# A change to a kernel

A Trainium2 kernel in raw Bass. Each change is traced through the code before it is run; then its result is given, and at the end why.

## The inputs

From the reference program:

~~~python
kernel_name = 'mk_seq_preln_d1_jaxref_r4_b1bb38'
~~~

The reference program's inputs, by name, type and shape:

~~~text
L0_attn_q_x: float32 [4, 2048, 256]
L0_attn_ln1_w: float32 [256]
L0_attn_ln1_b: float32 [256]
L0_attn_wq: float32 [256, 256]
L0_attn_bq: float32 [256]
L0_attn_wk: float32 [256, 256]
L0_attn_bk: float32 [256]
L0_attn_wv: float32 [256, 256]
L0_attn_bv: float32 [256]
L0_attn_wo: float32 [256, 256]
L0_attn_bo: float32 [256]
L0_attn_ln2_w: float32 [256]
L0_attn_ln2_b: float32 [256]
L0_attn_fc_w: float32 [256, 1024]
L0_attn_fc_b: float32 [1024]
L0_attn_proj_w: float32 [1024, 256]
L0_attn_proj_b: float32 [256]
L0_ffn_gate_w: float32 [8, 256]
L0_ffn_gate_b: float32 [8]
L0_ffn_expert_w: float32 [8, 256, 256]
L0_ffn_expert_b: float32 [8, 256]
~~~

## The kernel

This version passes the check below. Parts that the changes do not touch are left out, as marked.

~~~python
import numpy as np
from contextlib import ExitStack
import concourse.bass as bass
from concourse import mybir
BATCH, SEQ, D = 4, 2048, 256
H, HD = 16, 16
MLP = 4 * D
E = 8
TOP = 2
P = 128
NC = D // P
NM = MLP // P
T = 512
SUB = T // P
TILES = BATCH * SEQ // T
PER_BATCH = SEQ // T
RING = 4
XRING = 4
X2RING = 2
SLOTS = 4
NQ = 4
QT = T // NQ
TB = 4
TA = 2 * TB
GG = QT // TA
RG = 4
ROUNDS = GG // RG
K_PARTS, Q_PARTS = (0, 1, 0), (0, 0, 1)
KP = HD * len(K_PARTS)
TERMS = tuple(zip(K_PARTS, Q_PARTS))
EPS = 1e-5
DEN_EPS = 1e-6
LAG = {"L": 0, "DS": 0, "D1": 0, "X": 0, "D2": 0, "QK": 1, "VL": 1, "VT": 1, "B0": 1, "B9": 1, "Y": 2, "N": 2, "A2": 2, "R": 2,
       "H": 2, "J7": 3, "JA": 3, "XS": 4, "J2": 4, "Z": 4, "E": 4, "F1": 7, "F3": 7, "FX": 7, "XL": 7, "F2": 7}
FULL = ["L", "XS", "M1", "J2", "Y", "M2", "DS", "M3", "Z", "D1", "M4", "VL", "XL", "QK", "X", "E", "J7", "F1", "N", "D2", "A2", "F3",
        "FX", "R", "VT", "F2", "B0", "H", "B9", "JA"]
HEAD = ["L", "XS", "M1", "J2", "Y", "M2", "DS", "M3", "Z", "D1", "M4", "VL", "XL", "QK", "E", "X", "J7", "G", "N", "D2", "F1", "A2",
        "F3", "FX", "R", "VT", "F2", "B0", "H", "B9", "JA"]
def of_round(r):
    return "BC" if r[0] == "M" else r[0], int(r[1]) - 1
def rounds(name):
    out = {}
    for r in range(ROUNDS):
        c, b = {
            "pq_full0": (1, 0), "pq_free0": (1, 0), "pq_full1": (1, 0), "pq_free1": (1, 0), "rest_ready": (2, 0),
            "pt_free0": (0, r % 2 == 0), "pt_free1": (0, r % 2 == 1), "am_used": (0, 1),
            "ps_full0": (0, 2 * (r < ROUNDS - 1)), "ps_free0": (0, 2 * (r < ROUNDS - 1)),
            "ps_full1": (0, 2 * (r < ROUNDS - 1)), "ps_free1": (0, 2 * (r < ROUNDS - 1)),
            "nd_out": (0, 16 * (r == ROUNDS - 1)), "num_in": (0, 48 * (r == ROUNDS - 1)),
        }[name]
        out.update({f"B{r + 1}": int(b), f"C{r + 1}": c, f"M{r + 1}": int(b) + c})
    return out
INC = {
    "pt_full0": {"P": 1, "X": 1, "D2": 1, "VT": 1, "H": 1, "F2": 1, "G": 1},
    "pt_free0": {"P": 1, "X": 1, "D2": 1, "VT": 1, "H": 1, "F2": 1, "G": 1, **rounds("pt_free0")},
    "pt_full1": {"X": 1, "D2": 1, "VT": 1, "H": 1, "F2": 1},
    "pt_free1": {"X": 1, "D2": 1, "VT": 1, "H": 1, "F2": 1, **rounds("pt_free1")},
    "pq_full0": {"D2": 1, "F1": 1, "F3": 1, **rounds("pq_full0")},
    "pq_free0": {"D2": 1, "F1": 1, "F3": 1, **rounds("pq_free0")},
    "pq_full1": {"D2": 1, "F1": 1, "F3": 1, **rounds("pq_full1")},
    "pq_free1": {"D2": 1, "F1": 1, "F3": 1, **rounds("pq_free1")},
    "am_used": rounds("am_used"),
    "ps_full0": {"B0": 1, "B9": 1, "D2": 1, "A2": 1, "E": 1, "VT": 1, **rounds("ps_full0")},
    "ps_free0": {"B0": 1, "B9": 1, "D2": 1, "A2": 1, "E": 1, "VT": 1, **rounds("ps_free0")},
    "ps_full1": {"B0": 1, "B9": 1, "D2": 1, "A2": 1, "E": 1, "VT": 1, **rounds("ps_full1")},
    "ps_free1": {"B0": 1, "B9": 1, "D2": 1, "A2": 1, "E": 1, "VT": 1, **rounds("ps_free1")},
    "pj_full0": {"J7": 1}, "pj_free0": {"JA": 1}, "pj_full1": {"J7": 1}, "pj_free1": {"JA": 1},
    "x_in": {"L": 16},
    "x2_out": {"XS": 16}, "x2_in": {"XL": 16},
    "var_ready": {"DS": 1, "A2": 1}, "rstd_ready": {"DS": 1, "A2": 1},
    "varz_ready": {"J2": 1}, "rstdz_ready": {"J2": 1},
    "xhat_ready": {"D1": 1},
    "f_ready": {"D2": 2 * NC}, "hi_ready": {"D2": 2 * NC}, "lo_ready": {"D2": 2 * NC},
    "q_out": {"D2": 32}, "k_out": {"D2": 32}, "v_out": {"D2": 16},
    "q_in": {"QK": 96}, "k_in": {"QK": 96}, "v_in": {"VL": 16 * NQ},
    "nd_out": rounds("nd_out"), "num_in": rounds("num_in"),
    "attnT_ready": {"N": 1},
# ... lines 78 to 89 left out
class Place:
    def __init__(self, stage, i, base, rates):
        self.stage, self.i, self.base, self.rates = stage, i, base, rates
        self.t = i - LAG[stage] if stage in LAG else None
    def at(self, name, more=0):
        value = self.base.get(name, 0) + more
        for index, rate in self.rates:
            if rate.get(name, 0):
                value = index * rate[name] + value
        return value
def total(stages):
    out = {}
    for name, by in INC.items():
        out[name] = sum(by.get(s, 0) for s in stages)
    return out
def plus(a, b, times=1):
    return {k: a.get(k, 0) + times * b.get(k, 0) for k in INC}
def walk(eng, run):
    base = total(["P"])
    def stages(names, i, rates):
        nonlocal base
        for s in names:
            run(Place(s, i, base, rates))
            base = plus(base, total([s]))
    def loop(lo, hi, names):
        nonlocal base
        rate = total(names)
        at = base
        with eng.Fori(0, hi - lo) as k:
            stages(names, k + lo, [(k, rate)])
        base = plus(at, rate, hi - lo)
    first = ["L", "DS", "D1", "X", "D2"]
    second = ["QK", "VL", "VT", "B0", "B9"]
    late = ["XS", "J2", "Z", "E"]
    last = ["XL", "F1", "F3", "FX", "F2"]
    def without(names, *out):
        return [s for s in names if s not in out]
    stages(["L", "DS", "D1", "X", "D2"], 0, [])
    stages(["L", "DS", "D1", "VL", "QK", "X", "D2", "WS", "VT", "B0", "B9"], 1, [])
    stages([s.replace("M", "B") for s in without(FULL, "J7", "JA", *late, *last)], 2, [])
    stages(without(FULL, *late, *last), 3, [])
    loop(4, 7, without(FULL, *last))
    at, rate, head = base, total(FULL), total(HEAD)
    epoch = plus(head, rate, PER_BATCH - 1)
    with eng.Fori(0, 2) as e:
        stages(HEAD, e * PER_BATCH + 7, [(e, epoch)])
        with eng.Fori(0, PER_BATCH - 1) as k:
            stages(FULL, e * PER_BATCH + k + 8, [(e, epoch), (k, rate)])
# ... lines 138 to 144 left out
def build(nc, x, wqkv, wo, fcw, pjw, gw, ew, eb, cols, rows, ident_d, mask_d, out):
    f32 = mybir.dt.float32
    f32r = mybir.dt.float32r
    ALU = mybir.AluOpType
    ACT = mybir.ActivationFunctionType
    AX = mybir.AxisListType.X
    ctx = ExitStack()
    with ctx:
        def sb(name, shape, dt=f32):
            return ctx.enter_context(nc.sbuf_tensor(name, shape, dt))
        def sem(name):
            return ctx.enter_context(nc.semaphore(name))
        w_qkv = sb("w_qkv", [P, 3, NC, D])
# ... lines 158 to 163 left out
        NCOL = 4 * NC + 3 * NC + NM
        col = sb("col", [P, NCOL])
        ln1w, ln1b, ln2w, ln2b = (col[:, NC * n:NC * (n + 1)] for n in range(4))
        b_qkv = col[:, 8:8 + 3 * NC]
        b_fc = col[:, 8 + 3 * NC:8 + 3 * NC + NM]
        row = sb("row", [P, 2 * D + 2 * E])
        ident = sb("ident", [P, P])
        mask = sb("mask", [P, P])
        mhalf = sb("mhalf", [P, 2 * SUB])
        x_sb = sb("x_sb", [P, XRING, SUB, D])
# ... lines 174 to 176 left out
        w_fc32 = zT[:, 2:4].rearrange("p r c t -> p (r c t)").rearrange("p (c m) -> p c m", c=NC)
# ... lines 178 to 204 left out
        vb = sb("vb", [P, NQ * GG, 2 * HD])
# ... lines 206 to 209 left out
        vd = ot
# ... lines 211 to 223 left out
        choice_i = ctx.enter_context(nc.sbuf_tensor("choice_i", [P, 4], mybir.dt.int32))
        pt = [ctx.enter_context(nc.psum_tensor(f"pt{n}", [P, 512], f32)) for n in range(2)]
        pq = [ctx.enter_context(nc.psum_tensor(f"pq{n}", [P, 512], f32)) for n in range(2)]
        ps = [ctx.enter_context(nc.psum_tensor(f"ps{n}", [P, 512], f32)) for n in range(2)]
        pj = [ctx.enter_context(nc.psum_tensor(f"pj{n}", [P, 512], f32)) for n in range(2)]
        qk_dram = [nc.dram_tensor(f"scratch_{n}", (2, 2, 2, D, QT), f32, kind="Internal").ap() for n in "qk"]
        x2_dram = nc.dram_tensor("scratch_x2", (TILES, P, SUB, D), f32, kind="Internal").ap()
        v_dram = nc.dram_tensor("scratch_v", (D, T), f32, kind="Internal").ap()
        nd_dram = nc.dram_tensor("scratch_nd", (NQ, 2 * HD, H, QT), f32, kind="Internal").ap()
        S = {name: sem(name) for name in INC}
        w_in = [sem(f"w_in{n}") for n in range(9)]
        fold_done = sem("fold_done")
        const_done = sem("const_done")
        split_done = sem("split_done")
        x_t = x.rearrange("(n s p) d -> n p s d", s=SUB, p=P)
        out_t = out.rearrange("(n s p) d -> n p s d", s=SUB, p=P)
        block = ctx.enter_context(nc.Block())
        held = sem("held")
        def waiter(eng, own=False):
            def wait(name, value):
                if not isinstance(value, int) or value > 0:
                    eng.wait_ge(S[name], value)
                    if own and not isinstance(value, int):
                        eng.sem_inc(held, 1)
            return wait
        def qk_bank(j):
            return (ps[j], f"ps_full{j}") if j < NC else (pt[j - NC], f"pt_full{j - NC}")
        def vt_bank(u):
            return (pt[u], f"pt_full{u}") if u < 2 else (ps[u - 2], f"ps_full{u - 2}")
        def more_chosen(eng):
            return eng.value_load(choice_i[0:1, TOP:TOP + 1], min_val=0, max_val=1)
        @block.sync
        def _(sp):
            wait = waiter(sp, own=True)
            for n, (dst, src) in enumerate([
                (ident[:, :], ident_d), (col[:, :], cols), (w_qkv[:, :, :, :], wqkv), (row[:, :], rows),
                (mask[:, :], mask_d), (w_fc32, fcw), (w_o32, wo), (w_pj32, pjw),
                (w_g[:, :, :], gw),
            ]):
                sp.dma_start(dst, src).then_inc(w_in[n], 16)
            def run(p):
                at = p.at
                if p.stage == "L":
                    for u in range(2):
                        wait(f"pj_free{u}", at(f"pj_free{u}"))
                    sp.dma_start(x_sb[:, p.t % XRING], x_t[p.t]).then_inc(S["x_in"], 16)
                if p.stage == "XS":
                    for u in range(2):
                        wait(f"pj_free{u}", at(f"pj_free{u}"))
                    sp.dma_start(x2_dram[p.t], x2_sb[:, p.t % X2RING]).then_inc(S["x2_out"], 16)
                if p.stage == "XL":
                    wait("x2_out", at("x2_out"))
                    wait("out_stored", at("out_stored"))
                    sp.dma_start(out_sb[:, :, :], x2_dram[p.t]).then_inc(S["x2_in"], 16)
                if p.stage == "D2":
                    for n, c in enumerate("qk"):
# ... lines 280 to 283 left out
                                         hidden[:, NC * n + m].bitcast(f32).rearrange("p w (f t) -> p (w f) t", f=NQ)
                                         ).then_inc(S[f"{c}_out"], 16)
                if p.stage == "VL":
                    wait("v_out", at("v_out"))
                    wait("nd_out", at("nd_out"))
                    if isinstance(p.t, int) and p.t == 0:
                        sp.wait_ge(const_done, 4)
                    for j in range(NQ):
                        src = v_dram.rearrange("(h d) (j t) -> j d h t", d=HD, j=NQ)
                        sp.dma_start(vd[32 * j:32 * j + HD], src[j]).then_inc(S["v_in"], 16)
                if p.stage == "QK":
                    for b in range(2):
                        wait(f"ps_full{b}", at(f"ps_full{b}"))
                    for n, c, dst, parts in ((0, "q", qd, Q_PARTS), (1, "k", kd, K_PARTS)):
                        wait(f"{c}_out", at(f"{c}_out"))
                        for hf in range(2):
                            for r, w in enumerate(parts):
                                lo = 64 * hf + HD * r
                                sp.dma_start(dst[lo:lo + HD].bitcast(f32),
                                             qk_dram[n][w, hf].rearrange("q (d h) t -> d q (h t)", h=H)
                                             ).then_inc(S[f"{c}_in"], 16)
                if p.stage in ("B4", "M4"):
                    wait("pt_free0", at("pt_free0"))
                    wait("pt_free1", at("pt_free1", 1))
                    sp.dma_start(nd_dram.rearrange("j e h t -> (j e) (h t)"), ot[:, :, :].rearrange("p h t -> p (h t)")
                                 ).then_inc(S["nd_out"], 16)
                    wait("attnT_ready", at("attnT_ready"))
                    wait("nd_out", at("nd_out", 16))
                    for c, dst in ((0, num[:, 0]), (1, num[:, 1]), (2, den)):
                        src = nd_dram[:, P // H * c:P // H * (c + 1)].rearrange("j e h t -> (e h) j t")
                        sp.dma_start(dst.rearrange("p (j t) -> p j t", j=NQ), src).then_inc(S["num_in"], 16)
                if p.stage == "FX":
                    wait("choice_ready", at("choice_ready"))
                    more = more_chosen(sp)
                    with sp.If(more > 0):
                        with sp.Fori(0, E) as e:
                            sp.wait_ge(S["x_sum"], at("x_sum", 2 * e))
                            sp.sem_inc(held, 1)
                            sp.dma_start(w_x, ew[:, e]).then_inc(S["xw_in"], 16)
                            sp.dma_start(b_e[:, TOP], eb[:, e]).then_inc(S["xw_in"], 16)
                    with sp.Else():
                        sp.sem_inc(S["xw_in"], 32 * E)
                if p.stage == "F2":
                    for u in range(2):
                        wait(f"pt_free{u}", at(f"pt_free{u}", 1))
                    sp.dma_start(out_t[p.t], out_sb[:, :, :]).then_inc(S["out_stored"], 16)
            walk(sp, run)
            sp.wait_ge(S["out_stored"], 16 * (TILES + 1))
        @block.gpsimd
        def _(pool):
            wait = waiter(pool)
            nc.gpsimd.memset(mhalf[:, :], -0.5).then_inc(const_done, 1)
            nc.gpsimd.memset(vd[:, :, :], 0.0).then_inc(const_done, 1)
            nc.gpsimd.memset(vb[:, :, :], 1.0).then_inc(const_done, 1)
            nc.gpsimd.memset(held_act[:, :], 0.0).then_inc(const_done, 1)
            nc.gpsimd.memset(zero[:, :], 0.0).then_inc(const_done, 1)
            for j in range(NQ):
                nc.gpsimd.memset(den_eps[32 * j:32 * (j + 1)], DEN_EPS).then_inc(const_done, 1)
                pool.wait_ge(const_done, 6 + 2 * j)
                nc.gpsimd.memset(den_eps[32 * j:32 * j + HD], 0.0).then_inc(const_done, 1)
            pool.wait_ge(const_done, 5 + 2 * NQ)
            pool.wait_ge(w_in[3], 16)
            pool.sem_inc(S["s_ready"], 1)
            pool.sem_inc(S["acc_ready"], 1)
            pool.sem_inc(S["out_stored"], 16)
            for name in ("x_mm", "x_ge", "x_sum"):
                pool.sem_inc(S[name], 1)
            pool.sem_inc(S["xw_in"], 16)
            pool.sem_inc(S["chosen_in"], 16)
            def rows_of(lo):
                return row[:, lo:lo + D].unsqueeze(1).broadcast_to([P, SUB, D])
            def run(p):
                at = p.at
                if p.stage == "DS":
                    wait("var_ready", at("var_ready", 1))
                    nc.gpsimd.tensor_tensor(rs1[:, p.t % RING], var2[:, :, :],
                                            mhalf[:, :].rearrange("p (a s) -> p a s", a=2), ALU.pow).then_inc(S["rstd_ready"], 1)
                if p.stage == "Y":
                    wait("y_ready", at("y_ready", 1))
                    nc.gpsimd.tensor_tensor(x1[:, :, :], x1[:, :, :], rows_of(0), ALU.add).then_inc(S["yb_ready"], 1)
                    slot = x_sb[:, p.t % XRING]
                    nc.gpsimd.tensor_tensor(slot, slot, rows_of(D), ALU.add).then_inc(S["pool_chain"], 1)
                if p.stage == "A2":
                    slot = x_sb[:, p.t % XRING]
                    wait("var_ready", at("var_ready", 1))
                    nc.gpsimd.tensor_tensor(rs[:, :], var2[:, 0], mhalf[:, 0:SUB], ALU.pow).then_inc(S["rstd_ready"], 1)
                    for b in range(2):
                        wait(f"ps_free{b}", at(f"ps_free{b}", 1))
                    wait("pool_chain", at("pool_chain"))
                    pool.sem_inc(held, 1)
                    nc.gpsimd.tensor_tensor(slot, slot, x1[:, :, :], ALU.add).then_inc(S["s_ready"], 1)
                if p.stage == "J2":
                    wait("varz_ready", at("varz_ready", 1))
                    nc.gpsimd.tensor_tensor(rsz[:, :], varz[:, :], mhalf[:, 0:SUB], ALU.pow).then_inc(S["rstdz_ready"], 1)
            walk(pool, run)
        @block.scalar
        def _(act):
            wait = waiter(act)
            act.wait_ge(fold_done, 1)
            act.wait_ge(const_done, 5 + 2 * NQ)
            def run(p):
                at = p.at
                if p.stage == "X":
                    wait("rest_ready", at("rest_ready"))
                    wait("acc_ready", at("acc_ready"))
                    for c in range(NC):
                        wait(f"pt_full{c}", at(f"pt_full{c}", 1))
                        nc.scalar.activation(xhT[:, c], pt[c][:, :], ACT.Identity).then_inc(S[f"pt_free{c}"], 1)
                if p.stage == "D2":
                    nc.scalar.activation(held_act[:, 1:2], held_act[:, 0:1], ACT.Exp)
                    wait("acc_ready", at("acc_ready"))
                    wait("v_out", at("v_out"))
                    for m in range(NC):
                        wait(f"pq_full{m}", at(f"pq_full{m}", 1))
                        nc.scalar.activation(feat_v[:, m], pq[m][:, :], ACT.Identity,
                                             bias=b_qkv[:, 2 * NC + m:2 * NC + m + 1]).then_inc(S[f"pq_free{m}"], 1)
                    wait("v_in", at("v_in"))
                    for m in range(NC):
                        wait(f"pq_free{m}", at(f"pq_free{m}", 1))
                    act.dma_start(v_dram.rearrange("(c p) t -> p c t", p=P), feat_v[:, :, :]).then_inc(S["v_out"], 16)
                    wait("am_used", at("am_used"))
                    def rounded(j):
                        wait("f_ready", at("f_ready", j + 1))
                        src = (fq, fk)[j // NC][:, j % NC]
                        nc.scalar.activation(hidden[:, j, 0], src, ACT.Identity).then_inc(S["hi_ready"], 1)
                    for j in range(2 * NC):
                        bank, full = qk_bank(j)
                        wait(full, at(full, 1))
                        wait("f_ready", at("f_ready", max(j - 1, 0)))
                        nc.scalar.activation(expb[:, j % 2], bank[:, :], ACT.Exp, bias=b_qkv[:, j:j + 1])
                        nc.scalar.activation(relub[:, j % 2], bank[:, :], ACT.Relu,
                                             bias=b_qkv[:, j:j + 1]).then_inc(S[full.replace("full", "free")], 1)
                        if j:
                            rounded(j - 1)
                    rounded(2 * NC - 1)
                if p.stage == "VT":
                    for u in range(4):
                        bank, full = vt_bank(u)
                        wait(full, at(full, 1))
                        src = bank[:, :].rearrange("p (g j e) -> p j g e", g=4, j=NQ)[:, :, :, 0:HD]
                        dst = vb[:, :, :].rearrange("p (j g) e -> p j g e", j=NQ)[:, :, 4 * u:4 * u + 4, 0:HD]
                        nc.scalar.activation(dst, src, ACT.Identity).then_inc(S[full.replace("full", "free")], 1)
                if p.stage == "H":
                    for c in range(NC):
                        wait(f"pt_full{c}", at(f"pt_full{c}", 1))
                        nc.scalar.activation(hT[:, 0, c], pt[c][:, :], ACT.Identity).then_inc(S["h_round"], 1)
                if p.stage[0] in "BCM" and p.stage not in ("B0", "B9"):
                    parts, r = of_round(p.stage)
                    for u in range(2):
                        if "C" in parts:
                            m = 2 * r + u
                            wait(f"pq_full{u}", at(f"pq_full{u}", 1))
                            if m == 0:
                                wait("acc_ready", at("acc_ready"))
                                wait("q_out", at("q_out"))
                                wait("k_out", at("k_out"))
                            wait("rest_ready", at("rest_ready", u - 1 if r else 0))
                            nc.scalar.activation(gelub[:, u], pq[u][:, :], ACT.Gelu, bias=b_fc[:, m:m + 1])
                            nc.scalar.activation(hidden[:, m % SLOTS, 0], pq[u][:, :], ACT.Gelu,
                                                 bias=b_fc[:, m:m + 1]).then_inc(S[f"pq_free{u}"], 1)
                        if "B" in parts and u == 0:
                            wait("am_used", at("am_used", 1))
                            dst = ot[:, :, :].rearrange("p h (a g) -> p g (h a)", g=GG)
                            src = pt[r % 2][:, :].rearrange("p (g a) -> p g a", g=RG)
                            nc.scalar.activation(dst[:, RG * r:RG * (r + 1)], src, ACT.Identity,
                                                 bias=den_eps[:, :]).then_inc(S[f"pt_free{r % 2}"], 1)
                if p.stage == "E":
                    for c in range(NC):
                        wait(f"ps_full{c}", at(f"ps_full{c}", 1))
                        nc.scalar.activation(zT[:, p.t % RING, c], ps[c][:, :], ACT.Identity,
                                             accum_out=pooled[:, c, bass.ds(p.t % RING, 1)]).then_inc(S[f"ps_free{c}"], 1)
# ... lines 455 to 484 left out
                                act.wait_ge(S["x_mm"], at("x_mm", 2 * e + m + 1))
                                nc.scalar.activation(ge[:, m], pq[m][:, :], ACT.Gelu,
                                                     bias=b_e[:, TOP, m:m + 1]).then_inc(S["x_ge"], 1)
                    with act.Else():
                        act.sem_inc(S["x_ge"], 2 * E)
            walk(act, run)
        @block.vector
        def _(dve):
            wait = waiter(dve)
            dve.wait_ge(w_in[1], 16)
            dve.wait_ge(S["pt_full0"], 1)
            nc.vector.tensor_tensor(col[:, 8:8 + 3 * NC + NM], col[:, 8:8 + 3 * NC + NM],
                                    pt[0][:, 0:3 * NC + NM], ALU.add).then_inc(S["pt_free0"], 1)
            for n in range(3):
                for c in range(NC):
                    nc.vector.tensor_scalar(w_qkv[:, n, c], w_qkv[:, n, c], ln1w[:, c:c + 1], None, ALU.mult)
            for c in range(NC):
                last = nc.vector.tensor_scalar(w_fc32[:, c], w_fc32[:, c], ln2w[:, c:c + 1], None, ALU.mult)
            last.then_inc(fold_done, 1)
            dve.wait_ge(w_in[3], 16)
            dve.wait_ge(w_in[4], 16)
            dve.wait_ge(const_done, 4)
            def run(p):
                at = p.at
                links = [0]
                def link(ins):
                    links[0] += 1
                    ins.then_inc(S["dve_chain"], 1)
                    wait("dve_chain", at("dve_chain", links[0]))
                def transposed():
                    wait("pt_full0", at("pt_full0"))
                    wait("pt_full1", at("pt_full1"))
                def hold():
                    nc.vector.memset(held_at[:, :], 0.0)
                def stats(src, into):
                    hold()
                    for s in range(SUB):
                        last = nc.vector.bn_stats(stat[:, s], src[:, s])
                    link(last)
                    hold()
                    for s in range(SUB):
                        last = nc.vector.bn_aggr(into[:, s], stat[:, s])
                    link(last)
                def normed(dst, src, mean, rstd):
                    for s in range(SUB):
                        last = nc.vector.tensor_scalar(dst[:, s], src[:, s], mean(s), rstd(s), ALU.subtract, ALU.mult)
                    return last
                if p.stage in ("DS", "D1", "Y"):
                    slot = p.t % XRING
                    m1 = mv1[:, p.t % RING]
                    r1 = rs1[:, p.t % RING]
                if p.stage == "DS":
                    wait("x_in", at("x_in"))
                    stats(x_sb[:, slot], mv)
                    nc.vector.tensor_copy(m1, mv[:, :, :])
                    nc.vector.tensor_scalar(var2[:, 0], mv[:, :, 1], 1.0 + EPS, EPS * EPS, ALU.mult, ALU.add)
                    nc.vector.tensor_scalar(var2[:, 1], mv[:, :, 1], EPS, None, ALU.add).then_inc(S["var_ready"], 1)
                if p.stage == "D1":
                    wait("rstd_ready", at("rstd_ready"))
                    transposed()
                    wait("lo_ready", at("lo_ready"))
                    normed(xhat, x_sb[:, slot], lambda s: m1[:, s, 0:1], lambda s: r1[:, 0, s:s + 1]).then_inc(S["xhat_ready"], 1)
                if p.stage == "WS":
                    dve.wait_ge(fold_done, 1)
                    dve.wait_ge(w_in[6], 16)
                    dve.wait_ge(w_in[7], 16)
                    for n, (w, w32) in enumerate(((w_o, w_o32), (w_fc, w_fc32), (w_pj, w_pj32))):
                        nc.vector.tensor_copy(w[:, 0], w32).then_inc(split_done, 1)
                        dve.wait_ge(split_done, 2 * n + 1)
                        nc.vector.tensor_tensor(w[:, 1], w32, w[:, 0].bitcast(f32), ALU.subtract).then_inc(split_done, 1)
                if p.stage == "D2":
                    def rest(j):
                        wait("hi_ready", at("hi_ready", j + 1))
                        src = (fq, fk)[j // NC][:, j % NC]
                        nc.vector.tensor_tensor(hidden[:, j, 1], src, hidden[:, j, 0].bitcast(f32),
                                                ALU.subtract).then_inc(S["lo_ready"], 1)
                    for j in range(2 * NC):
                        _, full = qk_bank(j)
                        free = full.replace("full", "free")
                        wait(free, at(free, 1))
                        nc.vector.scalar_tensor_tensor((fq, fk)[j // NC][:, j % NC], expb[:, j % 2], 1.0, relub[:, j % 2],
                                                       ALU.min, ALU.add).then_inc(S["f_ready"], 1)
                        if j:
                            rest(j - 1)
                    rest(2 * NC - 1)
                def masked(h, k):
                    for b in range(2):
                        wait(f"ps_full{b}", at(f"ps_full{b}", k))
                        nc.vector.tensor_tensor(am[:, 2 * b + h].rearrange("p (g n) -> p g n", n=P),
                                                ps[b][:, :].rearrange("p (g n) -> p g n", n=P),
                                                mask[:, :].unsqueeze(1).broadcast_to([P, RG, P]),
                                                ALU.mult).then_inc(S[f"ps_free{b}"], 1)
                if p.stage == "B0":
                    wait("f_ready", at("f_ready"))
# ... lines 579 to 591 left out
                if p.stage == "H":
                    for c in range(NC):
                        wait("h_round", at("h_round", c + 1))
                        nc.vector.tensor_tensor(hT[:, 1, c], pt[c][:, :], hT[:, 0, c].bitcast(f32),
                                                ALU.subtract).then_inc(S[f"pt_free{c}"], 1)
                if p.stage == "N":
                    wait("num_in", at("num_in"))
# ... lines 599 to 602 left out
                if p.stage == "Y":
                    wait("s_ready", at("s_ready"))
                    wait("h_ready", at("h_ready"))
                    normed(x1, x_sb[:, slot], lambda s: m1[:, s, 0:1], lambda s: r1[:, 1, s:s + 1]).then_inc(S["y_ready"], 1)
                if p.stage == "A2":
                    wait("yb_ready", at("yb_ready"))
# ... lines 609 to 676 left out
                if p.stage == "F1":
                    wait("gate_ready", at("gate_ready"))
                    for m in range(NC):
                        wait(f"pq_free{m}", at(f"pq_free{m}", 1))
                        nc.vector.tensor_scalar(acc[:, m], ge[:, m], gtop[:, 0:1], None, ALU.mult).then_inc(S["acc_ready"], 1)
                if p.stage == "F3":
                    for m in range(NC):
                        wait(f"pq_free{m}", at(f"pq_free{m}", 1))
                        wait("acc_ready", at("acc_ready", m))
                        nc.vector.scalar_tensor_tensor(acc[:, m], ge3[:, m], gtop[:, 1:2], acc[:, m],
                                                       ALU.mult, ALU.add).then_inc(S["acc_ready"], 1)
                if p.stage == "FX":
                    more = more_chosen(dve)
                    with dve.If(more > 0):
                        with dve.Fori(0, E) as e:
                            for m in range(NC):
                                dve.wait_ge(S["x_ge"], at("x_ge", 2 * e + m + 1))
                                nc.vector.scalar_tensor_tensor(acc[:, m], ge[:, m], g8[:, REST, bass.ds(e, 1)], acc[:, m],
                                                               ALU.mult, ALU.add).then_inc(S["x_sum"], 1)
                    with dve.Else():
                        dve.sem_inc(S["x_sum"], 2 * E)
                if p.stage == "F2":
                    wait("x2_in", at("x2_in"))
                    for u in range(2):
                        wait(f"pt_full{u}", at(f"pt_full{u}", 1))
                        o = out_sb[:, 2 * u:2 * u + 2]
                        nc.vector.tensor_tensor(o, pt[u][:, :].rearrange("p (s d) -> p s d", d=D), o,
                                                ALU.add).then_inc(S[f"pt_free{u}"], 1)
            walk(dve, run)
        @block.tensor
        def _(pe):
            wait = waiter(pe)
            for n in (0, 1, 2, 5):
                pe.wait_ge(w_in[n], 16)
            for n in range(3 * NC + NM):
                for c in range(NC):
                    if n < 3 * NC:
                        w, b = w_qkv[:, n // NC, c, P * (n % NC):P * (n % NC + 1)], ln1b[:, c:c + 1]
                    else:
                        w, b = w_fc32[:, c, P * (n - 3 * NC):P * (n - 3 * NC + 1)], ln2b[:, c:c + 1]
                    last = nc.tensor.matmul(pt[0][:, n:n + 1], w, b, start=(c == 0), stop=(c == NC - 1))
            last.then_inc(S["pt_full0"], 1)
            pe.wait_ge(fold_done, 1)
            for n in range(6, 9):
                pe.wait_ge(w_in[n], 16)
            def run(p):
                at = p.at
                def bank_q(n, k):
                    wait(f"pq_free{n}", at(f"pq_free{n}", k))
                def transposed(bank, src, c):
                    for s in range(SUB):
                        last = nc.tensor.transpose(bank[:, P * s:P * (s + 1)], src[:, s, P * c:P * (c + 1)], ident[:, :])
                    return last
                def transposes(src):
                    for c in range(NC):
                        wait(f"pt_free{c}", at(f"pt_free{c}"))
                        transposed(pt[c], src, c).then_inc(S[f"pt_full{c}"], 1)
                def expert(w, m):
                    for c in range(NC):
                        last = nc.tensor.matmul(pq[m][:, :], w[:, c, P * m:P * (m + 1)], zT[:, p.t % RING, c],
                                                start=(c == 0), stop=(c == NC - 1))
                    return last
                def copied(k):
                    for c in range(2):
                        wait(f"pt_free{c}", at(f"pt_free{c}", k))
                if p.stage == "X":
                    wait("xhat_ready", at("xhat_ready"))
                    transposes(xhat)
                if p.stage == "D2":
                    copied(0)
                    for j in (4, 5, 0, 1, 2, 3):
                        bank, full = (pq[j % 2], f"pq_full{j % 2}") if j >= 2 * NC else qk_bank(j)
                        free = full.replace("full", "free")
                        wait(free, at(free))
                        for c in range(NC):
                            last = nc.tensor.matmul(bank[:, :], w_qkv[:, j // NC, c, P * (j % NC):P * (j % NC + 1)],
                                                    xhT[:, c], start=(c == 0), stop=(c == NC - 1))
                        last.then_inc(S[full], 1)
                if p.stage == "VT":
                    wait("v_in", at("v_in"))
                    for u in range(4):
                        bank, full = vt_bank(u)
                        free = full.replace("full", "free")
                        wait(free, at(free))
                        for g in range(4):
                            last = nc.tensor.transpose(bank[:, P * g:P * (g + 1)],
                                                       vd[:, :, :].rearrange("p h t -> p (h t)")[:, 4 * u + g::GG], ident[:, :])
                        last.then_inc(S[full], 1)
                def scores(r, h):
                    def group(src, j, g):
                        return src[64 * (j // 2):64 * (j // 2) + KP, j % 2, RG * r + g::GG]
                    for g in range(RG):
                        for j in (h, h + 2):
                            last = nc.tensor.matmul(ps[j // 2][:, P * g:P * (g + 1)], group(kd, j, g), group(qd, j, g),
                                                    start=True, stop=True)
                            if g == RG - 1:
                                last.then_inc(S[f"ps_full{j // 2}"], 1)
                def weighted(r):
                    for g in range(RG):
                        for j in range(NQ):
                            last = nc.tensor.matmul(pt[r % 2][32 * j:32 * j + 32, P * g:P * (g + 1)], vb[:, GG * j + RG * r + g],
                                                    am[:, j, P * g:P * (g + 1)], start=True, stop=True)
                    last.then_inc(S["am_used"], 1)
# ... lines 780 to 793 left out
                def up(m):
                    bank_q(m % 2, 0)
                    if m == 0:
                        wait("h_round", at("h_round"))
                        copied(0)
                    order = [(a, b, c) for a, cb in ((0, (0, 1)), (1, (0,))) for c in range(NC) for b in cb]
                    for n, (a, b, c) in enumerate(order):
                        last = nc.tensor.matmul(pq[m % 2][:, :], w_fc[:, b, c, P * m:P * (m + 1)], hT[:, a, c],
                                                start=(n == 0), stop=(n == len(order) - 1))
                    last.then_inc(S[f"pq_full{m % 2}"], 1)
# ... lines 804 to 810 left out
                elif p.stage[0] in "BCM":
                    parts, r = of_round(p.stage)
                    for u in range(2):
                        if "C" in parts:
                            up(2 * r + u)
                        if "B" in parts and u == 0:
                            for c in (0, 1) if r == 0 else (r % 2,):
                                wait(f"pt_free{c}", at(f"pt_free{c}"))
                            for b in range(2):
                                wait(f"ps_free{b}", at(f"ps_free{b}"))
# ... lines 821 to 889 left out
def kernel(**inputs):
# ... lines 891 to 893 left out
    def chunks(w):
        return np.moveaxis(w.reshape(-1, P, *w.shape[1:]), 1, 0)
    def heads_inner(w):
        return np.swapaxes(w.reshape(*w.shape[:-1], H, HD), -1, -2).reshape(w.shape)
    arrays = {
# ... lines 899 to 908 left out
        "rows": np.tile(np.concatenate([get["attn_bo"], get["attn_proj_b"], get["ffn_gate_b"],
# ... lines 910 to 915 left out
    for name, a in arrays.items():
        a = np.ascontiguousarray(a)
        maps[f"in_{name}"] = a
        args.append(nc.dram_tensor(f"in_{name}", a.shape, mybir.dt.from_np(a.dtype), kind="ExternalInput").ap())
    out = nc.dram_tensor("out", (BATCH * SEQ, D), mybir.dt.float32, kind="ExternalOutput").ap()
# ... lines 921 to 924 left out
~~~

## The check

Each version is built for the chip and then run in the instruction-level simulator with its race detector on. The run must end, and the outputs must be finite and agree with the reference within bounds. A version can fail by a data race, a semaphore race, a deadlock, NaN or inf, wrong values, a read of memory that it has not written, or a refusal by the build. The simulator fills memory that was never written with NaN and refuses most reads of bytes that still belong to an earlier tile. The race detector takes semaphore waits and drains, with what follows from them, as order. Queue order serves between TensorE's matmuls and transposes, except in the row-tile case below; on another engine it does not order a compute instruction's write after an earlier compute instruction's read, whatever the distance. It also counts as data races, when nothing orders them, two engines on one PSUM bank and 32-partition quadrant, reads included; two matmuls from different row tiles of one tiling mode into one bank and quadrant; and two Pool instructions in which different Q7 cores both read or both write the same 16 partitions, the cores being counted from each operand's start partition. A wait on an engine's compute instruction covers its earlier compute instructions. Most reads of SBUF or PSUM bytes last written under another tensor's name are refused, padding included.

## Change 1, to the kernel above

~~~diff
--- before.py
+++ after.py
@@ -51,8 +51,8 @@
         out.update({f"B{r + 1}": int(b), f"C{r + 1}": c, f"M{r + 1}": int(b) + c})
     return out
 INC = {
-    "pt_full0": {"P": 1, "X": 1, "D2": 1, "VT": 1, "H": 1, "F2": 1, "G": 1},
-    "pt_free0": {"P": 1, "X": 1, "D2": 1, "VT": 1, "H": 1, "F2": 1, "G": 1, **rounds("pt_free0")},
+    "pt_full0": {"W1": 1, "WS": 1, "X": 1, "D2": 1, "VT": 1, "H": 1, "F2": 1, "G": 1},
+    "pt_free0": {"W1": 1, "WS": 1, "X": 1, "D2": 1, "VT": 1, "H": 1, "F2": 1, "G": 1, **rounds("pt_free0")},
     "pt_full1": {"X": 1, "D2": 1, "VT": 1, "H": 1, "F2": 1},
     "pt_free1": {"X": 1, "D2": 1, "VT": 1, "H": 1, "F2": 1, **rounds("pt_free1")},
     "pq_full0": {"D2": 1, "F1": 1, "F3": 1, **rounds("pq_full0")},
@@ -60,12 +60,12 @@
     "pq_full1": {"D2": 1, "F1": 1, "F3": 1, **rounds("pq_full1")},
     "pq_free1": {"D2": 1, "F1": 1, "F3": 1, **rounds("pq_free1")},
     "am_used": rounds("am_used"),
-    "ps_full0": {"B0": 1, "B9": 1, "D2": 1, "A2": 1, "E": 1, "VT": 1, **rounds("ps_full0")},
-    "ps_free0": {"B0": 1, "B9": 1, "D2": 1, "A2": 1, "E": 1, "VT": 1, **rounds("ps_free0")},
-    "ps_full1": {"B0": 1, "B9": 1, "D2": 1, "A2": 1, "E": 1, "VT": 1, **rounds("ps_full1")},
-    "ps_free1": {"B0": 1, "B9": 1, "D2": 1, "A2": 1, "E": 1, "VT": 1, **rounds("ps_free1")},
+    "ps_full0": {"B0": 1, "B9": 1, "D2": 1, "A2": 1, "E": 1, **rounds("ps_full0")},
+    "ps_free0": {"B0": 1, "B9": 1, "D2": 1, "A2": 1, "E": 1, **rounds("ps_free0")},
+    "ps_full1": {"B0": 1, "B9": 1, "D2": 1, "A2": 1, "E": 1, **rounds("ps_full1")},
+    "ps_free1": {"B0": 1, "B9": 1, "D2": 1, "A2": 1, "E": 1, **rounds("ps_free1")},
     "pj_full0": {"J7": 1}, "pj_free0": {"JA": 1}, "pj_full1": {"J7": 1}, "pj_free1": {"JA": 1},
-    "x_in": {"L": 16},
+    "x_in": {"P": 16, "L": 16},
     "x2_out": {"XS": 16}, "x2_in": {"XL": 16},
     "var_ready": {"DS": 1, "A2": 1}, "rstd_ready": {"DS": 1, "A2": 1},
     "varz_ready": {"J2": 1}, "rstdz_ready": {"J2": 1},
@@ -124,8 +124,10 @@
     last = ["XL", "F1", "F3", "FX", "F2"]
     def without(names, *out):
         return [s for s in names if s not in out]
-    stages(["L", "DS", "D1", "X", "D2"], 0, [])
-    stages(["L", "DS", "D1", "VL", "QK", "X", "D2", "WS", "VT", "B0", "B9"], 1, [])
+    stages(["DS"], 0, [])
+    stages(["L"], 1, [])
+    stages(["D1", "W1", "X", "D2"], 0, [])
+    stages(["DS", "D1", "VL", "QK", "X", "D2", "WS", "VT", "B0", "B9"], 1, [])
     stages([s.replace("M", "B") for s in without(FULL, "J7", "JA", *late, *last)], 2, [])
     stages(without(FULL, *late, *last), 3, [])
     loop(4, 7, without(FULL, *last))
@@ -248,13 +250,12 @@
             return wait
         def qk_bank(j):
             return (ps[j], f"ps_full{j}") if j < NC else (pt[j - NC], f"pt_full{j - NC}")
-        def vt_bank(u):
-            return (pt[u], f"pt_full{u}") if u < 2 else (ps[u - 2], f"ps_full{u - 2}")
         def more_chosen(eng):
             return eng.value_load(choice_i[0:1, TOP:TOP + 1], min_val=0, max_val=1)
         @block.sync
         def _(sp):
             wait = waiter(sp, own=True)
+            sp.dma_start(x_sb[:, 0], x_t[0]).then_inc(S["x_in"], 16)
             for n, (dst, src) in enumerate([
                 (ident[:, :], ident_d), (col[:, :], cols), (w_qkv[:, :, :, :], wqkv), (row[:, :], rows),
                 (mask[:, :], mask_d), (w_fc32, fcw), (w_o32, wo), (w_pj32, pjw),
@@ -290,7 +291,7 @@
                         sp.wait_ge(const_done, 4)
                     for j in range(NQ):
                         src = v_dram.rearrange("(h d) (j t) -> j d h t", d=HD, j=NQ)
-                        sp.dma_start(vd[32 * j:32 * j + HD], src[j]).then_inc(S["v_in"], 16)
+                        sp.dma_start(vd[j:NQ * HD:NQ], src[j]).then_inc(S["v_in"], 16)
                 if p.stage == "QK":
                     for b in range(2):
                         wait(f"ps_full{b}", at(f"ps_full{b}"))
@@ -298,8 +299,8 @@
                         wait(f"{c}_out", at(f"{c}_out"))
                         for hf in range(2):
                             for r, w in enumerate(parts):
-                                lo = 64 * hf + HD * r
-                                sp.dma_start(dst[lo:lo + HD].bitcast(f32),
+                                lo = 64 * hf + r
+                                sp.dma_start(dst[lo:lo + KP:len(parts)].bitcast(f32),
                                              qk_dram[n][w, hf].rearrange("q (d h) t -> d q (h t)", h=H)
                                              ).then_inc(S[f"{c}_in"], 16)
                 if p.stage in ("B4", "M4"):
@@ -417,12 +418,11 @@
                             rounded(j - 1)
                     rounded(2 * NC - 1)
                 if p.stage == "VT":
-                    for u in range(4):
-                        bank, full = vt_bank(u)
-                        wait(full, at(full, 1))
-                        src = bank[:, :].rearrange("p (g j e) -> p j g e", g=4, j=NQ)[:, :, :, 0:HD]
-                        dst = vb[:, :, :].rearrange("p (j g) e -> p j g e", j=NQ)[:, :, 4 * u:4 * u + 4, 0:HD]
-                        nc.scalar.activation(dst, src, ACT.Identity).then_inc(S[full.replace("full", "free")], 1)
+                    for u in range(2):
+                        wait(f"pt_full{u}", at(f"pt_full{u}", 1))
+                        src = pt[u][:, :].rearrange("p (g d j) -> p j g d", d=HD, j=NQ)
+                        dst = vb[:, :, :].rearrange("p (j g) e -> p j g e", j=NQ)[:, :, GG // 2 * u:GG // 2 * (u + 1), 0:HD]
+                        nc.scalar.activation(dst, src, ACT.Identity).then_inc(S[f"pt_free{u}"], 1)
                 if p.stage == "H":
                     for c in range(NC):
                         wait(f"pt_full{c}", at(f"pt_full{c}", 1))
@@ -491,19 +491,6 @@
         @block.vector
         def _(dve):
             wait = waiter(dve)
-            dve.wait_ge(w_in[1], 16)
-            dve.wait_ge(S["pt_full0"], 1)
-            nc.vector.tensor_tensor(col[:, 8:8 + 3 * NC + NM], col[:, 8:8 + 3 * NC + NM],
-                                    pt[0][:, 0:3 * NC + NM], ALU.add).then_inc(S["pt_free0"], 1)
-            for n in range(3):
-                for c in range(NC):
-                    nc.vector.tensor_scalar(w_qkv[:, n, c], w_qkv[:, n, c], ln1w[:, c:c + 1], None, ALU.mult)
-            for c in range(NC):
-                last = nc.vector.tensor_scalar(w_fc32[:, c], w_fc32[:, c], ln2w[:, c:c + 1], None, ALU.mult)
-            last.then_inc(fold_done, 1)
-            dve.wait_ge(w_in[3], 16)
-            dve.wait_ge(w_in[4], 16)
-            dve.wait_ge(const_done, 4)
             def run(p):
                 at = p.at
                 links = [0]
@@ -544,8 +531,24 @@
                     transposed()
                     wait("lo_ready", at("lo_ready"))
                     normed(xhat, x_sb[:, slot], lambda s: m1[:, s, 0:1], lambda s: r1[:, 0, s:s + 1]).then_inc(S["xhat_ready"], 1)
+                if p.stage == "W1":
+                    dve.wait_ge(w_in[1], 16)
+                    dve.wait_ge(const_done, 4)
+                    wait("pt_full0", at("pt_full0", 1))
+                    nc.vector.tensor_tensor(b_qkv, b_qkv, pt[0][:, 0:3 * NC], ALU.add).then_inc(S["pt_free0"], 1)
+                    for n in range(3):
+                        for c in range(NC):
+                            last = nc.vector.tensor_scalar(w_qkv[:, n, c], w_qkv[:, n, c], ln1w[:, c:c + 1], None, ALU.mult)
+                    last.then_inc(fold_done, 1)
                 if p.stage == "WS":
-                    dve.wait_ge(fold_done, 1)
+                    wait("pt_full0", at("pt_full0", 1))
+                    nc.vector.tensor_tensor(b_fc, b_fc, pt[0][:, 0:NM], ALU.add).then_inc(S["pt_free0"], 1)
+                    for c in range(NC):
+                        last = nc.vector.tensor_scalar(w_fc32[:, c], w_fc32[:, c], ln2w[:, c:c + 1], None, ALU.mult)
+                    last.then_inc(fold_done, 1)
+                    dve.wait_ge(fold_done, 2)
+                    dve.wait_ge(w_in[3], 16)
+                    dve.wait_ge(w_in[4], 16)
                     dve.wait_ge(w_in[6], 16)
                     dve.wait_ge(w_in[7], 16)
                     for n, (w, w32) in enumerate(((w_o, w_o32), (w_fc, w_fc32), (w_pj, w_pj32))):
@@ -706,18 +709,7 @@
         @block.tensor
         def _(pe):
             wait = waiter(pe)
-            for n in (0, 1, 2, 5):
-                pe.wait_ge(w_in[n], 16)
-            for n in range(3 * NC + NM):
-                for c in range(NC):
-                    if n < 3 * NC:
-                        w, b = w_qkv[:, n // NC, c, P * (n % NC):P * (n % NC + 1)], ln1b[:, c:c + 1]
-                    else:
-                        w, b = w_fc32[:, c, P * (n - 3 * NC):P * (n - 3 * NC + 1)], ln2b[:, c:c + 1]
-                    last = nc.tensor.matmul(pt[0][:, n:n + 1], w, b, start=(c == 0), stop=(c == NC - 1))
-            last.then_inc(S["pt_full0"], 1)
-            pe.wait_ge(fold_done, 1)
-            for n in range(6, 9):
+            for n in range(3):
                 pe.wait_ge(w_in[n], 16)
             def run(p):
                 at = p.at
@@ -739,6 +731,22 @@
                 def copied(k):
                     for c in range(2):
                         wait(f"pt_free{c}", at(f"pt_free{c}", k))
+                if p.stage == "W1":
+                    for n in range(3 * NC):
+                        for c in range(NC):
+                            last = nc.tensor.matmul(pt[0][:, n:n + 1], w_qkv[:, n // NC, c, P * (n % NC):P * (n % NC + 1)],
+                                                    ln1b[:, c:c + 1], start=(c == 0), stop=(c == NC - 1))
+                    last.then_inc(S["pt_full0"], 1)
+                    pe.wait_ge(fold_done, 1)
+                if p.stage == "WS":
+                    for n in range(5, 9):
+                        pe.wait_ge(w_in[n], 16)
+                    wait("pt_free0", at("pt_free0"))
+                    for n in range(NM):
+                        for c in range(NC):
+                            last = nc.tensor.matmul(pt[0][:, n:n + 1], w_fc32[:, c, P * n:P * (n + 1)], ln2b[:, c:c + 1],
+                                                    start=(c == 0), stop=(c == NC - 1))
+                    last.then_inc(S["pt_full0"], 1)
                 if p.stage == "X":
                     wait("xhat_ready", at("xhat_ready"))
                     transposes(xhat)
@@ -754,14 +762,12 @@
                         last.then_inc(S[full], 1)
                 if p.stage == "VT":
                     wait("v_in", at("v_in"))
-                    for u in range(4):
-                        bank, full = vt_bank(u)
-                        free = full.replace("full", "free")
-                        wait(free, at(free))
-                        for g in range(4):
-                            last = nc.tensor.transpose(bank[:, P * g:P * (g + 1)],
-                                                       vd[:, :, :].rearrange("p h t -> p (h t)")[:, 4 * u + g::GG], ident[:, :])
-                        last.then_inc(S[full], 1)
+                    rows, n = vd[0:NQ * HD].rearrange("p h t -> p (h t)"), NQ * HD
+                    for u in range(2):
+                        wait(f"pt_free{u}", at(f"pt_free{u}"))
+                        for g in range(GG // 2):
+                            last = nc.tensor.transpose(pt[u][:, n * g:n * (g + 1)], rows[:, GG // 2 * u + g::GG], ident[0:n, 0:n])
+                        last.then_inc(S[f"pt_full{u}"], 1)
                 def scores(r, h):
                     def group(src, j, g):
                         return src[64 * (j // 2):64 * (j // 2) + KP, j % 2, RG * r + g::GG]
~~~

### Trace

1. Hunks in diff order.
- `INC`: `pt_full0`/`pt_free0` lose `"P"` and gain `"W1"` and `"WS"`. `ps_full*`/`ps_free*` lose `"VT"`. `x_in` gains `"P": 16`.
- `walk`: the start is now DS(0), L(1), then D1, W1, X, D2 at 0, then DS, D1, VL, QK, ... at 1 without L.
- `vt_bank` is gone. SP issues `x_sb[:, 0]` first, incrementing `x_in`.
- VL destination is `vd[j:64:4]`. QK destination is `dst[lo:lo+48:3]`, with `lo = 64 * hf + r`.
- ACT VT has two trips over pt0/pt1.
- The DVE prologue moves into W1 (`b_qkv`, `w_qkv`) and WS (`b_fc`, `w_fc32`), with `fold_done` reaching 2.
- The PE prologue splits likewise. PE VT uses 64-row transposes in two banks.

2. Tables for pt0. Does W1 balance? PE W1 makes one increment of `pt_full0` (value 1). DVE waits `at("pt_full0", 1)` = 0+1 and increments `pt_free0` to 1. PE X waits `at("pt_free0")` = 1 before its transposes. WS: PE waits `pt_free0` for all earlier frees, W1, X, D2, X, D2 = 5, then increments `pt_full0` to 6. DVE waits 6 and frees to 6. VT on PE waits `pt_free0` = 6. The counts agree, and the bank changes hands by waits.

3. Operands of W1. PE waits `w_in[0..2]`, that is ident, col and w_qkv. DVE waits `w_in[1]` for col, and its write of `w_qkv` follows `pt_full0`, which follows the PE reads and PE's wait on `w_in[2]`. PE then waits `fold_done` 1 before D2 reads the scaled weights. ACT waits `fold_done` 1 at its start, and `b_qkv` was written earlier on DVE. The two `fold_done` increments come from one engine in order, with PE's next WS increment of `pt_full0` between them, so `>= 1` has one source. Closed.

4. Operands of WS. PE waits `w_in[5..8]` and then reads `w_fc32`. DVE scales it after `pt_full0`, then `dve.wait_ge(fold_done, 2)` before the splits read it. Row and mask waits (3 and 4) moved here. Stages before it on DVE (DS, D1, W1, D2) use neither. The first mask use is B0, after WS. `b_fc` is read by ACT only in C parts, from trip 3, after many waits on later DVE increments such as `f_ready`. Closed.

5. VT layout. vd row is 4d+j, d 0..15, j 0..3: the DMA for j = 0 takes rows 0, 4, ..., 60 and for j = 3 rows 3, ..., 63, 16 each. The step sits in dim 0 of a DMA, which is where a DMA takes its partitions. The row length is 16*128 = 2048; `rows[:, 8u+g::16]` has 128 columns. The transpose of [64, 128] gives [128, 64] at `pt[u][:, 64g:64g+64]`, and eight of them fill 512 columns, one bank. ACT reads `(g d j)`, g = 8, column 64g+4d+j, correct for rows 4d+j. The destination groups are 8u..8u+7 of 16 for each j. First trip u=0 covers 0..7, last u=1 covers 8..15. Complete. The identity is cut to 64x64, matching the contraction.

6. Does vb reach `weighted` in time? Half the copies were formerly signalled through `ps_free`. Now both are through `pt_free0` and `pt_free1`, and round 1 on PE waits both: `for c in (0, 1) if r == 0`. The old readers of vb precede VT's transposes in PE order, so ACT's `pt_full` wait covers them. B0 waits `ps_free` for A2's or D2's frees with VT's increments gone from both the table and code. Consistent.

7. QK layout. r = 0 gives rows 0, 3, ..., 45; r = 1 gives 1, ..., 46; r = 2 gives 2, ..., 47. With hf = 1 the same from 64. Together they fill the 48 rows that `scores` reads. q and k both use row 3d+r, so each product pairs the same d and the same term. The semaphores still total 96. Nothing is lost there.

8. `x_in`. What stands between the DMA of tile 0 and that of tile 1? SP issues `sp.dma_start(x_sb[:, 0], x_t[0]).then_inc(S["x_in"], 16)`, then nine weight DMAs with their own semaphores, none waited on. Walk on SP: DS(0) has no SP action. L at 1: `wait("pj_free0", 0)` and `wait("pj_free1", 0)` emit nothing, since the helper skips value 0. So `x_sb[:, 1]` is issued at once, also incrementing `x_in` by 16.

9. The consumer. DVE DS(0): `wait("x_in", at("x_in"))` with base P = 16, so `x_in >= 16`, then `bn_stats` on `x_sb[:, 0]`. DS(1) later waits 32. Can tile 1's increments meet the first wait? Both DMAs increment the same semaphore and no wait of SP or anyone else separates them. The Trainium skill's page on DMA bandwidth and descriptors says completion is not FIFO per issuing engine, and that two DMAs in flight on one semaphore can let the wait for the first pass on increments of the second. Eight nonzero parts from each could make 16 with tile 0 not fully landed.

10. Did the earlier order hold this apart? Before, L(1) came after D2(0) on SP, whose DMAs of q and k read `hidden`, written after the statistics of tile 0; the D2 wait lines are partly left out, but some such wait has to order them. Now L(1) precedes D2(0). Nothing in L(1) depends on DS(0). Other shared DMA semaphores, such as `v_in` 64, `q_in` 96 and `num_in` 48, are waited at the whole total, so those are unaffected. L(2) still follows D2(1), whose data come after DS(1), so only the first pair is exposed.

11. Deadlock check. DVE DS(0) needs x only. Pool's DS needs `w_in[3]` and its constants. D1 waits `rstd_ready` and zero-valued table entries. W1 then pairs with PE. No cycle shows. The aliases of `w_o32` and `w_pj32` are in left-out lines and are not judged.

12. Weighing. Layouts, bank counts and folds close. The open place is `x_in >= 16` in DS(0) with two unordered +16 DMAs outstanding. It arises on every build and is the first compute wait of DVE. In a simulated run tile 0 probably lands first, so values would be right, but a detector that does not order DMA completions should report a wait that different increments can meet. The same gap could be named a data race on `x_sb[:, 0]`, less likely first. The forecast is a semaphore race on `x_in`.

Verdict before the run: it fails with a semaphore race (chance of passing: 12 in 100).

### Result

The version failed with a semaphore race.

~~~text
SemaphoreRace: SP (I-62) increments semaphore 117:x_in from 16 to 32 and is not ordered after DVE (I-3127)'s wait for it >= 16, which can be met by SP (I-52) (incremented it to 16) and also by this update: on hardware the wait may pass after either.
~~~

## Trying a fix

Steps 8 to 10 found it: SP I-52 loads tile 0 and I-62 is L(1), both adding 16 to `x_in` unwaited, so DVE I-3127's `>= 16` in DS(0) can be met by either. Tile 0 needs its own semaphore, which keeps both early loads.

~~~diff
--- before.py
+++ after.py
@@ -66,5 +66,5 @@
     "ps_free1": {"B0": 1, "B9": 1, "D2": 1, "A2": 1, "E": 1, **rounds("ps_free1")},
     "pj_full0": {"J7": 1}, "pj_free0": {"JA": 1}, "pj_full1": {"J7": 1}, "pj_free1": {"JA": 1},
-    "x_in": {"P": 16, "L": 16},
+    "x_in": {"L": 16},
     "x2_out": {"XS": 16}, "x2_in": {"XL": 16},
     "var_ready": {"DS": 1, "A2": 1}, "rstd_ready": {"DS": 1, "A2": 1},
@@ -234,5 +234,5 @@
         nd_dram = nc.dram_tensor("scratch_nd", (NQ, 2 * HD, H, QT), f32, kind="Internal").ap()
         S = {name: sem(name) for name in INC}
-        w_in = [sem(f"w_in{n}") for n in range(9)]
+        w_in = [sem(f"w_in{n}") for n in range(10)]
         fold_done = sem("fold_done")
         const_done = sem("const_done")
@@ -256,5 +256,5 @@
         def _(sp):
             wait = waiter(sp, own=True)
-            sp.dma_start(x_sb[:, 0], x_t[0]).then_inc(S["x_in"], 16)
+            sp.dma_start(x_sb[:, 0], x_t[0]).then_inc(w_in[9], 16)
             for n, (dst, src) in enumerate([
                 (ident[:, :], ident_d), (col[:, :], cols), (w_qkv[:, :, :, :], wqkv), (row[:, :], rows),
@@ -522,4 +522,6 @@
                     r1 = rs1[:, p.t % RING]
                 if p.stage == "DS":
+                    if isinstance(p.t, int) and p.t == 0:
+                        dve.wait_ge(w_in[9], 16)
                     wait("x_in", at("x_in"))
                     stats(x_sb[:, slot], mv)
~~~

DS(0) waits on `w_in[9]`, which only tile 0's DMA raises; its `x_in` wait has value 0 and is skipped. L(1) then brings `x_in` to 16, DS(1) waits for 16, and every later count falls by the same 16. L(2) stays behind D2(1), likely ordered after DS(1) by the left-out waits. One more semaphore is needed. The main risk is a second fault in the new starting order or the packed layouts, hidden until now. Chance of passing: 77 in 100.

The patched version passed the check.

The pass confirms that a separate semaphore for tile 0 removes the race, and no second fault showed under this check; the patched version was not run on a chip. It cures the fault and gives up neither early load, at the cost of one more semaphore. A wait of SP for `x_in >= 16` before L(1) would also have ordered the increments, but it would have held that load until tile 0 had landed. The forecast leaned on left-out lines for L(2), which it marked as likely.

## Why change 1 failed

The deciding rule is that an increment which a wait did not count races with it when it can help meet the wait in place of those that were counted and is ordered neither after the wait nor after the increments that were counted. The Trainium skill's page on DMA bandwidth and descriptors agrees: two DMAs in flight on one semaphore can fill a count before the first has fully landed.

A chip could be harmed: `bn_stats` may read part of tile 0 before it lands (not run). In the kernel before the change L(1) stood after D2(0) on SP, likely held by a D2 wait in the left-out lines.

The trace in hindsight. The forecast was right. Step 8 decided it by finding the two +16 loads with no emitted wait between them, and step 9 tied them to the wait for 16 in DS(0). Step 10 rested on left-out lines for the D2 waits that had ordered L(1) before. The result settles the doubt in step 12 between a semaphore race and a data race on `x_sb[:, 0]`. The patched version keeps the new layouts, bank counts and folds as the change wrote them, so its pass supports steps 2 to 7 under this check.

To carry over. When a load is hoisted or a stage list is reordered, check whether two DMAs can now be in flight on one semaphore while a consumer waits for the first one's count. Look for an emitted wait that orders the second DMA after the consumer's wait or after the first DMA's full count; an unrelated wait between the two issues does not serve, and a table value of 0 here emits none.
